# A change to a kernel

A Trainium2 kernel in raw Bass. Each change is traced through the code before it is run; then its result is given, and at the end why.

## The inputs

From the reference program:

~~~python
kernel_name = 'mk_xattn_ffn_d1_seqx_r4_7ac368'
~~~

The reference program's inputs, by name, type and shape:

~~~text
x: float32 [16, 256, 256]
ctx_1024: float32 [16, 256, 256]
mask_1x1xSxS2_ik0: int32 [1, 1, 256, 256]
L0_xattn_Wq_w: float32 [256, 256]
L0_xattn_Wq_b: float32 [256]
L0_xattn_Wk_w: float32 [256, 256]
L0_xattn_Wk_b: float32 [256]
L0_xattn_Wv_w: float32 [256, 256]
L0_xattn_Wv_b: float32 [256]
L0_xattn_Wo_w: float32 [256, 256]
L0_xattn_Wo_b: float32 [256]
L0_ffn_gate_w: float32 [8, 256]
L0_ffn_experts_gate_up: float32 [8, 704, 256]
L0_ffn_experts_down: float32 [8, 256, 352]
L0_ffn_shared_gate_w: float32 [704, 256]
L0_ffn_shared_up_w: float32 [704, 256]
L0_ffn_shared_down_w: float32 [256, 704]
L0_ffn_shared_expert_gate_w: float32 [1, 256]
~~~

## The kernel

This version passes the check below. Parts that the changes do not touch are left out, as marked.

~~~python
import concourse.bass as bass
from concourse import mybir
from contextlib import ExitStack
FP32 = mybir.dt.float32
FP16 = mybir.dt.float16
BF16 = mybir.dt.bfloat16
INT32 = mybir.dt.int32
UINT32 = mybir.dt.uint32
ALU = mybir.AluOpType
ACT = mybir.ActivationFunctionType
AX = mybir.AxisListType
P = 128
D = 256
NB = 16
SEQ = 256
TOK = NB * SEQ
NT = TOK // P
TT = SEQ // P
DC = D // P
H = 16
DK = D // H
NP = H // 2
HG = 4
HP = HG // 2
NE = 8
INTER = 352
NX = NE + 2
IC = [128, 128, 96]
FW = 2 * DC * INTER + len(IC) * D
NC = len(IC)
SHARED = 2 * INTER
TAIL = SHARED - 5 * P
SUP = [(0, 2 * NC), (DC * 2 * NC * P + NC * D, 2 * NC - 1)]
SDOWN = [DC * 2 * NC * P, 2 * FW - NC * D]
UP0 = DC * INTER
DOWN0 = 2 * DC * INTER
ROWS = 48
EPS = 1e-5
MASKED = 2.0 ** 30
SCALE = DK ** -0.5
BLK = 512
NBLK = TOK // BLK
BT = BLK // P
TOPK = 2
NTILE = TOPK * TOK // P + NE - 1
REGION = TOK + P
XROWS = NE * REGION
NG = NE + 1
FILL = 6
BEFORE = 7
CHUNK = 256
STEPS = [(blk, e) for blk in range(NBLK) for e in range(2)]
SW = 2 * 2 * FW
TERMS = ((0, 0), (1, 0), (0, 1))
QUARTERS = ((0, 0), (1, 1), (0, 1), (1, 0))
def merged(n, c):
    return n % 2 == 1 and c == NC - 1
def ups(n, c):
    return (2 * NC - 1) * (n // 2) + NC * (n % 2) + c + 1
class Routing:
    pass
def block_kernel(nc, x, ctx, mask, w_in, bias_in, w_o, ffn_in, gate_in, ident_in, consts_in, tri_in, out, qk_scratch,
                 m_scratch, den_scratch, hT_dram, sw_dram, expert_rows, sorted_out):
    with ExitStack() as life:
        sb = lambda stack, n, s, t: stack.enter_context(nc.sbuf_tensor(n, s, t))
        sem = lambda n: life.enter_context(nc.semaphore(n))
# ... lines 67 to 71 left out
        moe.identh = sb(life, "identh", [P, P], FP16)
# ... lines 73 to 107 left out
        moe.ps_st = [life.enter_context(nc.psum_tensor(f"ps_st{i}", [P, 4 * SEQ], FP32)) for i in range(2)]
        moe.ps_o = life.enter_context(nc.psum_tensor("ps_o", [P, HG * SEQ], FP32))
        moe.ps_m = [life.enter_context(nc.psum_tensor(f"ps_m{i}", [P, 2 * SEQ], FP32)) for i in range(2)]
# ... lines 111 to 118 left out
        moe.ps_d = [moe.ps_o[:, 0:2 * D], moe.ps_o[:, 2 * D:4 * D], moe.ps_m[0][:, :], moe.ps_m[1][:, :]]
# ... lines 120 to 126 left out
        def carve(cols, kind, parts=P):
            width = cols if kind == FP16 else 2 * cols
            at = used[0]
            used[0] += (width + 15) // 16 * 16
            region = moe.qk[0][0:parts, :, :].rearrange("p a t -> p (a t)")[:, at:at + width]
            return region if kind == FP16 else region.bitcast(kind)
# ... lines 133 to 136 left out
        moe.after = carve(NE, INT32)
# ... lines 138 to 142 left out
def attention(nc, sb, sem, xr, fwh, fwl, ident, moe, x, ctx, mask, w_in, bias_in, w_o, ffn_in, gate_in, ident_in,
              consts_in, tri_in, qk_scratch, m_scratch, den_scratch, hT_dram, sw_dram, expert_rows):
    identh, neghalf, gh, gl = moe.identh, moe.neghalf, moe.gh, moe.gl
    ones = moe.tri[:, P:2 * P]
    with ExitStack() as here:
        t = lambda n, s, d: sb(here, n, s, d)
        WA = 3 * DC * D + HP * D
        STAGE = FW // 2
# ... lines 151 to 206 left out
        WQ, WK, WV, WO = 0, DC * D, 2 * DC * D, 3 * DC * D
# ... lines 208 to 244 left out
        ITER = NB + 5
        LATE, AWAY = 1, 2
        LAG_S, LAG_T, LAG_V = 8, 20, 21
# ... lines 248 to 258 left out
        RING = ("mt", "rt", "xt", "ct", "q", "k", "v", "ht", "o", "rk")
        def uses(i, u):
            return [(kind, b) for kind in RING for b in range(NB + 1) if when.get((kind, b)) == 8 * i + u]
        def now(kind, i, u):
            return [b for b in range(NB) if when.get((kind, b)) == 8 * i + u]
# ... lines 264 to 273 left out
        def wait_bank(eng, k):
            if use[k] // 2:
                eng.wait_ge(s_free[use[k] % 2], use[k] // 2)
        def units(i, u):
            g = 8 * i + u
            found = []
            for late in (LAG_S, LAG_T, LAG_V):
                found.append(divmod(g - late, 8) if 0 <= g - late < 8 * NB else None)
            return found
        pair, before = {}, {}
# ... lines 284 to 293 left out
        def wait_pair(eng, k):
            if before[k]:
                eng.wait_ge(s_mx if before[k][0] == "S" else s_e, before[k][1] + 1)
        halves = [(e, part) for e in [NE, NE + 1, *range(NE)] for part in range(2)]
        EXTRA, EXTRA_FROM = len(halves) - NB + 1, 5
# ... lines 299 to 305 left out
        def dividing(i, u):
            g = 8 * i + u - LAG_V - 7
            late = NB - 1
            usual = [(b, g - 8 * b) for b in range(max(0, g // 8 - 1), min(late, g // 8 + 1)) if 0 <= g - 8 * b <= 8]
            return usual + [(late, step) for n, step in enumerate((0, 1, 2, 3, 4, 6, 7)) if g == 8 * late + n]
        def sums_across(eng, b):
            eng.wait_ge(s_oc, b + 1)
            if b:
                eng.wait_ge(s_rw, 32 * b)
            for half, sums in enumerate((oj, odd)):
                eng.dma_start(den[64 * half:64 * half + 64, :],
                              sums[DK:P:32, :].rearrange("j (k c) -> j k c", k=16)).then_inc(s_dr, 16)
        def join(eng, b):
            eng.wait_ge(s_dr, 32 * (b + 1))
            for j in range(4):
                eng.dma_start(oj[32 * j + DK:32 * j + 2 * DK, :], odd[32 * j:32 * j + DK, :]).then_inc(s_join, 16)
        def shares_out(eng, b):
            eng.wait_ge(s_rc, b + 1)
            for half in range(2):
                shares = den_scratch[b, 1, :].rearrange("(j a k c) -> a j k c", a=2, j=4, k=16)[half, :, :, :]
                eng.dma_start(shares, den[64 * half:64 * half + 64, :]).then_inc(s_rw, 16)
        def shares_in(eng, b):
            eng.wait_ge(s_rw, 32 * (b + 1))
            if b:
                eng.wait_ge(s_onl, b)
            shares = den_scratch[b, 1, :].rearrange("(r c) -> r c", c=HP * SEQ)
            eng.dma_start(rb[:, :], shares.unsqueeze(1).broadcast_to([8, DK, HP * SEQ])).then_inc(s_rr, 16)
# ... lines 333 to 339 left out
        FROM, SKIP = 8 * NB + LAG_S, (143, 149, 155)
        filler = dict(zip((g for g in range(FROM, 8 * ITER) if g not in SKIP), queue))
        LAST_T = 8 * NB - 1 + LAG_T
# ... lines 343 to 346 left out
        def filled(i, u):
            return filler.get(8 * i + u)
        def down_to(n, j):
            return (ps_st[0] if n < 2 else ps_o)[:, j * D:(j + 1) * D]
        def taken(i, u, kind):
            found = filler.get(8 * i + u - 1)
            return found[1:] if found and found[0] == kind else None
# ... lines 354 to 361 left out
        ps_g, ps_u, ps_d = moe.ps_g, moe.ps_u, moe.ps_d
# ... lines 363 to 365 left out
        def _(eng):
            xv = x.rearrange("(n p) d -> p n d", p=P)
            cv = ctx.rearrange("(b t p) d -> b p t d", p=P, t=TT)
            def load_c(b):
                if b:
                    eng.wait_ge(s_ct, b)
                eng.dma_start(c32[:, :, :], cv[b, :, :, :]).then_inc(s_c, 16)
# ... lines 373 to 383 left out
            def load_x(n):
                eng.dma_start(xr[:, 4 * n:4 * n + 4, :], xv[:, 4 * n:4 * n + 4, :]).then_inc(s_x[n], 16)
# ... lines 386 to 392 left out
            def load_half(j):
                eng.wait_ge(s_awl, 3 + j)
                if j and halves[j - 1][0] >= NE:
                    e, part = halves[j - 1]
                    cols = slice(part * STAGE, (part + 1) * STAGE)
                    for n, w in enumerate((fwh, fwl)):
                        whole = slice((e - NE) * FW + cols.start, (e - NE) * FW + cols.stop)
                        eng.dma_start(sw_dram[n, :, whole], w[:, place(e), cols]).then_inc(s_sw, 16)
                e, part = halves[j]
                eng.dma_start(aw32[:, :], ffn_in[e, :, part * STAGE:(part + 1) * STAGE]).then_inc(s_fw, 16)
            for i in range(ITER):
                if i != 1:
# ... lines 405 to 479 left out
        def _(eng):
            chain = [0]
            def link(ins):
                chain[0] += 1
                ins.then_inc(s_pch, 1)
                eng.wait_ge(s_pch, chain[0])
            eng.memset(neghalf[:, :], -0.5).then_inc(s_const, 1)
            eng.wait_ge(s_const, 1)
            def power(b):
                eng.wait_ge(s_stat, b + 1)
                if b >= 2:
                    eng.wait_ge(s_xn, b - 1)
                link(eng.tensor_scalar(ve[b % 2][:, :], mv[b % 2][:, :, 1], EPS, None, ALU.add))
                eng.tensor_tensor(rstd[b % 2][:, :], ve[b % 2][:, :], neghalf[:, 0:TT], ALU.pow).then_inc(s_pow, 1)
# ... lines 494 to 508 left out
            def halves_of(j):
                e, part = halves[j]
                pieces = [slice(n * STAGE // 4, (n + 1) * STAGE // 4) for n in range(4)]
                return (e, pieces, *(w[:, place(e), part * STAGE:(part + 1) * STAGE] for w in (fwh, fwl)))
            def high_half(j):
                e, pieces, hi, _ = halves_of(j)
                eng.wait_ge(s_fw, 16 * (j + 1))
                if e == place(NE):
                    eng.wait_ge(s_sw, 16 * 8)
                for cols in pieces:
                    last = eng.tensor_copy(hi[:, cols], aw32[:, cols])
                last.then_inc(s_fwd, 1)
            def low_half(j):
                _, pieces, hi, lo = halves_of(j)
                eng.wait_ge(s_fwd, j + 1)
                for cols in pieces:
                    last = eng.tensor_tensor(lo[:, cols], aw32[:, cols], hi[:, cols], ALU.subtract)
                last.then_inc(s_awl, 1)
# ... lines 527 to 562 left out
            for b in range(ITER - 7, NB):
                eng.wait_ge(s_rh, b + 1)
                eng.wait_ge(s_rl, b + 1)
                scatter(eng, moe, b, hrow[b % 3], expert_rows)
        @block.scalar
        def _(eng):
# ... lines 569 to 595 left out
            for i in range(ITER):
                for u in range(8):
# ... lines 598 to 650 left out
                    if (i, u) == (0, 2):
# ... lines 652 to 661 left out
                        eng.activation(identb[:, :], ident[:, :], ACT.Copy).then_inc(s_idb, 1)
                        eng.activation(identh[:, :], ident[:, :], ACT.Copy).then_inc(s_idb, 1)
                    _, st, pv = units(i, u)
                    if st:
# ... lines 666 to 723 left out
        def _(eng):
            chain = [0]
            def link(ins):
                chain[0] += 1
                ins.then_inc(s_dch, 1)
                eng.wait_ge(s_dch, chain[0])
            def stats(b):
                eng.wait_ge(s_x[b // 2], 16)
                if b >= 2:
                    eng.wait_ge(s_pow, b - 1)
                for tt in range(TT):
                    last = eng.bn_stats(st6[:, tt, :], xr[:, TT * b + tt, :])
                link(last)
                for tt in range(TT):
                    last = eng.bn_aggr(mv[b % 2][:, tt, :], st6[:, tt, :])
                link(last)
                eng.nop().then_inc(s_stat, 1)
            def normalise(b):
                eng.wait_ge(s_pow, b + 1)
                link(eng.tensor_tensor(rsa[:, :], rstd[b % 2][:, :], anyq[:, :], ALU.mult))
                if b:
                    eng.wait_ge(s_xt, b)
                if b >= 6:
                    eng.wait_ge(s_rl, b - 5)
                for tt in range(TT):
                    last = eng.tensor_scalar(xn[:, tt, :], xr[:, TT * b + tt, :], mv[b % 2][:, tt, 0:1],
                                             rsa[:, tt:tt + 1], ALU.subtract, ALU.mult)
                last.then_inc(s_xn, 1)
                eng.wait_ge(s_xn, b + 1)
# ... lines 753 to 795 left out
            def combine_filler(n):
                blk, e = STEPS[n]
                for j in range(BT):
                    if j % 2 == 0:
                        eng.wait_ge(moe.f_dn, 2 * n + j // 2 + 1)
                    if j == 0 and n:
                        eng.wait_ge(moe.f_acc, 2 * n)
                    tile = xr[:, BT * blk + j, :]
                    src = down_to(n, j)
                    last = eng.scalar_tensor_tensor(tile, src, moe.wshared[:, BT * blk + j:BT * blk + j + 1], tile,
                                                    ALU.mult, ALU.add)
                    if j % 2:
                        last.then_inc(moe.f_acc, 1)
            eng.memset(bhl[:, :], 0.0).then_inc(s_ones, 1)
            stats(0)
# ... lines 811 to 937 left out
        def _(eng):
            mm = eng.matmul
            def masks(ps, plain, turned):
                for hh, c in QUARTERS:
                    rows, to = slice(64 * hh, 64 * hh + 64), slice(64 * c, 64 * c + 64)
                    bias = plain if hh == c else turned
                    mm(ps[to, 2 * hh * SEQ:2 * (hh + 1) * SEQ], identb[rows, rows],
                       bias[rows, :].unsqueeze(1).broadcast_to([64, 2, SEQ]), start=True, stop=False)
            def scores(b, n):
# ... lines 947 to 955 left out
                for pp in range(2):
                    for hh, c in QUARTERS:
                        rows = slice(64 * hh, 64 * hh + ROWS)
                        at, first = (2 * hh + pp) * SEQ, qt * P + 64 * c
                        last = mm(ps_s[64 * c:64 * c + 64, at:at + SEQ], qs[b % 3][rows, 2 * hg + pp, first:first + 64],
                                  ks[b % 3][rows, 2 * hg + pp, :], start=False, stop=pp == 1)
                last.then_inc(s_s, 1)
            def scores_t(b, n):
# ... lines 964 to 969 left out
                for pp in range(2):
                    for hh, c in QUARTERS:
                        rows = slice(64 * hh, 64 * hh + ROWS + 1)
                        at, first = (2 * hh + pp) * SEQ, kt * P + 64 * c
                        last = mm(ps_t[64 * c:64 * c + 64, at:at + SEQ], ks[b % 3][rows, 2 * hg + pp, first:first + 64],
                                  qs[b % 3][rows, 2 * hg + pp, :], start=False, stop=pp == 1)
                last.then_inc(s_st, 1)
            def values(b, hg):
# ... lines 978 to 985 left out
                for kt in range(TT):
                    for j in range(4):
                        last = mm(ps_o[32 * j:32 * j + DK + 1, hg * SEQ:(hg + 1) * SEQ], vx[b % 3][:, kt, 4 * hg + j, :],
                                  expo[(8 * b + 2 * hg + kt) % 4][:, 2 * (j % 2) + j // 2, :], start=kt == 0, stop=kt == TT - 1)
                last.then_inc(s_pv, 1)
            def transposes(kind, b, src):
                wait_bank(eng, (kind, b))
                o = bank((kind, b))
                for dc in range(DC):
                    for tt in range(TT):
                        at = dc * SEQ + tt * P
                        last = eng.transpose(o[:, at:at + P], src[:, tt, dc * P:(dc + 1) * P], ident[:, :])
                return last
            def project(kind, b, w0, srcT, ones, bias):
                wait_bank(eng, (kind, b))
                o = bank((kind, b))
                for hh in range(2):
                    oo = o[:, hh * SEQ:(hh + 1) * SEQ]
                    mm(oo, bhl[:, bias * D + hh * P:bias * D + (hh + 1) * P], ones, start=True, stop=False)
                    for dc in range(DC):
                        at = w0 + dc * D + hh * P
                        for wl, xl in TERMS:
                            w = (awh, awl)[wl]
                            last = mm(oo, w[:, at:at + P], srcT[xl][:, dc * SEQ:(dc + 1) * SEQ], start=False,
                                      stop=dc == DC - 1 and xl == 1)
                return last
            def shared_piece(i, u):
                piece = filled(i, u)
                if piece and piece[0] == "up":
# ... lines 1015 to 1022 left out
                    for half, o, s_out in ((0, ps_g[side(k)], moe.f_gd), (1, ps_u[side(k)], moe.f_ud)):
# ... lines 1024 to 1033 left out
                        if behind_down.get(k) is not None:
                            eng.wait_ge(moe.f_acc, 2 * behind_down[k] + half + 1)
                        shared_up(eng, moe, n, c, half, o).then_inc(s_out, 1)
                elif piece:
# ... lines 1038 to 1045 left out
                    else:
                        eng.wait_ge(moe.f_acc, 2 * n)
                    for j in range(BT):
                        last = shared_down(eng, moe, n, j, down_to(n, j), f_hi[n % 2], f_lo[n % 2])
# ... lines 1050 to 1052 left out
            for i in range(ITER):
                for u in range(8):
# ... lines 1055 to 1060 left out
                    for kind, b in uses(i, u):
                        if kind == "o":
                            wait_bank(eng, (kind, b))
                            eng.wait_ge(s_onl, b + 1)
                            for tt in range(TT):
                                o = bank((kind, b))[:, tt * D:(tt + 1) * D]
                                mm(o, ones, bhl[:, 3 * D:4 * D], start=True, stop=False)
                                for hg in range(HP):
                                    for wl, xl in TERMS:
                                        w = (woh, wol)[wl]
                                        last = mm(o, (onh, onl)[xl][:, hg, tt * P:(tt + 1) * P],
                                                  w[:, hg * D:(hg + 1) * D], start=False,
                                                  stop=hg == HP - 1 and xl == 1)
                            last.then_inc(s_o, 1)
                        elif kind == "ht":
# ... lines 1076 to 1121 left out
                        elif kind == "v":
# ... lines 1123 to 1125 left out
                            for tt in range(TT):
                                o = bank((kind, b))[:, tt * D:(tt + 1) * D]
                                mm(o, ones, bhl[:, 2 * D:3 * D], start=True, stop=False)
                                for dc in range(DC):
                                    for wl, xl in TERMS:
                                        w = (awh, awl)[wl]
                                        at = dc * SEQ + tt * P
                                        last = mm(o, cT[xl][:, at:at + P], w[:, WV + dc * D:WV + (dc + 1) * D],
                                                  start=False, stop=dc == DC - 1 and xl == 1)
                            last.then_inc(s_v, 1)
                    if (i, u) == (0, 2):
# ... lines 1137 to 1144 left out
                        for qt in range(TT):
                            last = mm(bank("any")[:, qt * P:(qt + 1) * P], anyq[:, qt:qt + 1].broadcast_to([P, P]), ident[:, :],
                                      start=True, stop=True)
                        last.then_inc(s_anyb, 1)
# ... lines 1149 to 1155 left out
def route(eng, link, moe, b, s_sel):
# ... lines 1157 to 1163 left out
        last = eng.max(moe.best[:, TT * b + tt, :], moe.sc[:, tt, :])
    link(last)
    for tt in range(TT):
        last = eng.max_index(moe.which[:, tt, :], moe.best[:, TT * b + tt, :], moe.sc[:, tt, :])
# ... lines 1168 to 1172 left out
    eng.tensor_tensor(moe.sel[:, b % 2, :, :], moe.chosen[:, 0, :, :], moe.chosen[:, 1, :, :], ALU.add).then_inc(s_sel, 1)
def logits(eng, link, moe, ps, s_sub):
    found = ps[:, 0:16 * TT].rearrange("p (t c) -> p t c", c=16)
    eng.tensor_copy(moe.gate[:, :], found[:, :, NE])
    link(eng.tensor_reduce(moe.top[:, :], found[:, :, 0:NE], axis=AX.X, op=ALU.max))
    eng.tensor_tensor(moe.ex[:, :, :], found[:, :, 0:NE], moe.top[:, :].unsqueeze(2).broadcast_to([P, TT, NE]),
                      ALU.subtract).then_inc(s_sub, 1)
def ranks(eng, moe, ps, b):
    below, ones = moe.tri[:, 0:P], moe.tri[:, P:2 * P]
    first, second = moe.sel[:, b % 2, 0, :], moe.sel[:, b % 2, 1, :]
    eng.matmul(ps[:, 64:72], below, first, start=True, stop=True)
    eng.matmul(ps[:, 72:80], below, second, start=True, stop=False)
    eng.matmul(ps[:, 72:80], ones, first, start=False, stop=True)
    eng.matmul(ps[:, 80:88], ones, first, start=True, stop=False)
    return eng.matmul(ps[:, 80:88], ones, second, start=False, stop=True)
def places(eng, link, moe, ps):
    link(eng.tensor_tensor(moe.place[:, :, :], ps[:, 64:80].rearrange("p (t e) -> p t e", t=TT),
                           moe.base.unsqueeze(1).broadcast_to([P, TT, NE]), ALU.add))
    link(eng.tensor_tensor(moe.base, ps[:, 80:88], moe.base, ALU.add))
def slots_of(eng, link, moe, b):
    rows = slice(TT * b, TT * b + TT)
    link(eng.tensor_tensor(moe.pick[:, :, :, :], moe.chosen[:, :, :, :],
                           moe.place[:, :, :].unsqueeze(1).broadcast_to([P, TOPK, TT, NE]), ALU.mult))
    link(eng.tensor_reduce(moe.slotf[:, :, :], moe.pick[:, :, :, :], axis=AX.X, op=ALU.add))
    eng.tensor_copy(moe.slot[:, :, rows], moe.slotf[:, :, :]).then_inc(moe.s_slot, 1)
def scatter(eng, moe, b, hrow, expert_rows):
    eng.wait_ge(moe.s_slot, b + 1)
    for tt in range(TT):
        for j in range(TOPK):
            n = TT * b + tt
            eng.indirect_dma_start(expert_rows, bass.IndirectOffsetOnAxis(moe.slot[:, j, n:n + 1], 0),
                                   hrow[:, tt, :], None).then_inc(moe.s_sc[b % 3], 16)
def exponentials(eng, moe, b):
    eng.activation(moe.ex[:, :, :], moe.ex[:, :, :], ACT.Exp).then_inc(moe.s_ex, 1)
    eng.activation(moe.wshared[:, TT * b:TT * b + TT], moe.gate[:, :], ACT.Exp, scale=-1.0).then_inc(moe.s_ex, 1)
def transpose_rows(eng, moe, ps, hrow):
    o = ps[:, :].bitcast(FP16)
    for part in range(2 * DC):
        for tt in range(TT):
            at = part * SEQ + tt * P
            last = eng.transpose(o[:, at:at + P], hrow[:, tt, part * P:(part + 1) * P], moe.identh[:, :])
    return last
def router(eng, moe, ps, hT):
    for tt in range(TT):
        for dc in range(DC):
            for wl, xl in TERMS:
                last = eng.matmul(ps[:, 16 * tt:16 * tt + NG], hT[:, xl, dc, tt * P:(tt + 1) * P],
                                  (moe.gh, moe.gl)[wl][:, dc, :], start=dc == 0 and (wl, xl) == (0, 0),
                                  stop=dc == DC - 1 and xl == 1)
    return last
def shared_weights(eng, moe, sw_dram, i):
    cols = slice(i * CHUNK, (i + 1) * CHUNK)
    part = sum(cols.start >= end for end in (SDOWN[0], SUP[1][0], SDOWN[1]))
    eng.dma_start(moe.sw[:, :, cols], sw_dram[:, :, cols].rearrange("l p w -> p l w")).then_inc(moe.f_w[part], 16)
def chunks(part):
    ends = (0, SDOWN[0], SUP[1][0], SDOWN[1], 2 * FW)
    return 16 * ((ends[part + 1] - ends[part]) // CHUNK)
def shared_rows(eng, moe, hT_dram, blk):
    if blk >= 2:
        eng.wait_ge(moe.f_gd, NC * 2 * (blk - 1))
    eng.dma_start(moe.hT[blk % 2][:, :, :, :, :].rearrange("p b l c t -> p b (l c t)"),
                  hT_dram[2 * blk:2 * blk + 2, :, :].rearrange("b p c -> p b c")).then_inc(moe.f_ht[blk % 2], 16)
def shared_gate(eng, link, moe, tiles):
    eng.wait_ge(moe.s_ex, 2 * (tiles[-1] // TT + 1))
    cols = moe.wshared[:, tiles[0]:tiles[-1] + 1]
    link(eng.tensor_scalar(cols, cols, 1.0, None, ALU.add))
    link(eng.reciprocal(cols, cols))
def shared_up(eng, moe, n, c, half, o):
    blk, e = STEPS[n]
    first, blocks = SUP[e]
    col = (blocks // 2 + c) if half else blocks - 1 if merged(n, c) else c
    for dc in range(DC):
        at = first + (dc * blocks + col) * P
        for wl, xl in TERMS:
            last = eng.matmul(o[:, :], moe.sw[:, wl, at:at + P], moe.hT[blk % 2][:, :, xl, dc, :],
                              start=dc == 0 and (wl, xl) == (0, 0), stop=dc == DC - 1 and xl == 1)
    return last
def shared_down(eng, moe, n, j, o, hh, hl):
    e = STEPS[n][1]
    for c in range(NC):
        at = SDOWN[e] + c * D
        for wl, xl in ((0, 0), (1, 0)) if merged(n, c) else TERMS:
            last = eng.matmul(o, (hh, hl)[xl][:, c, j * P:(j + 1) * P], moe.sw[:, wl, at:at + D],
                              start=c == 0 and (wl, xl) == (0, 0),
                              stop=c == NC - 1 and (wl, xl) == ((1, 0) if merged(n, c) else (0, 1)))
    return last
def ffn(nc, sb, sem, xr, fwh, fwl, ident, moe, consts_in, hT_dram, sw_dram, expert_rows, sorted_out, out):
    identh, best, wshared, slot = moe.identh, moe.best, moe.wshared, moe.slot
    if True:
        NGB = 5
        NXG, NHR, NHT, LATER = 4, 3, 4, 3
        carve = moe.carve
        consts = moe.consts
        regions = consts[:, 0:NE]
        tile_starts = consts[:, 2 * NE:2 * NE + NT]
        tile_ids = consts[:, 2 * NE + NT:2 * NE + NT + NTILE]
        zero_row, after = moe.zero_row, moe.after
        prod = carve(TOPK * NT * NE, FP32).rearrange("p (j n e) -> p j n e", j=TOPK, n=NT)
        cmp_ = carve(NE * NT, FP32)
        cross = carve(NTILE * (NE - 1), FP32, 1).rearrange("p (n e) -> p n e", n=NTILE)
        ends = [carve(NE, FP32) for i in range(2)]
        ntl = carve(NE, FP32)
        held = carve(NE, FP32)
        step_up = carve(NE, FP32)
        emapf = carve(NTILE, FP32, 1)
        emap = carve(NTILE, INT32, 1)
        rowsf = carve(NTILE, FP32, 1)
        rowmap = carve(NTILE, INT32, 1)
        norm = moe.xn[:, :, :].rearrange("p t d -> p (t d)")
        slotf, shift, packed = (norm[:, TOPK * NT * i:TOPK * NT * (i + 1)].rearrange("p (j n) -> p j n", j=TOPK) for i in range(3))
        packed = packed.bitcast(UINT32)
        flat_expo = [e[:, :, :].rearrange("p a t -> p (a t)") for e in moe.expo]
        halfs = [e.bitcast(FP16) for e in flat_expo]
        xgT = [halfs[0][:, 2 * D * i:2 * D * (i + 1)].rearrange("p (l c t) -> p l c t", l=2, c=DC) for i in range(NXG)]
        ys = [flat_expo[1][:, D * (i + 1):D * (i + 2)] for i in range(3)]
        ya = [y.rearrange("p (j d) -> p j d", j=TOPK)
              for y in (flat_expo[2][:, 0:2 * D], flat_expo[2][:, 2 * D:4 * D], flat_expo[3][:, 0:2 * D],
                        flat_expo[3][:, 2 * D:4 * D], moe.vx[0][:, 0:2 * D])]
        gs, hf, hh, hl = moe.gs, moe.hf, moe.hh, moe.hl
        ps_g, ps_u, ps_d = moe.ps_g, moe.ps_u, moe.ps_d
        wide = 2 * NC * P
        hr = [halfs[2][:, 0:wide], halfs[2][:, wide:2 * wide], halfs[3][:, 0:wide]]
        hrT = [h.rearrange("p (l c t) -> p l c t", l=2, c=NC)
               for h in (moe.awl[:, 0:wide], moe.awl[:, wide:2 * wide], moe.hl0[:, 0:wide], moe.hl0[:, wide:2 * wide])]
        f_c, f_after = moe.f_c, moe.f_after
        f_pad = sem("f_pad"); f_emap = sem("f_emap")
        f_rows = sem("f_rows")
        f_gd, f_ud, f_si, f_hf, f_hh = moe.f_gd, moe.f_ud, moe.f_si, moe.f_hf, moe.f_hh
        f_hl, f_dn, f_acc = moe.f_hl, moe.f_dn, moe.f_acc
        f_out = sem("f_out")
        f_dch = sem("f_dch")
        r_x = [sem(f"r_x{i}") for i in range(NXG)]
        r_hx = [sem(f"r_hx{i}") for i in range(NHT)]
        r_g = sem("r_g"); r_u = sem("r_u"); r_si = sem("r_si"); r_hf = sem("r_hf")
        r_hh = sem("r_hh"); r_hl = sem("r_hl"); r_y = sem("r_y"); r_ys = sem("r_ys")
        r_pad = sem("r_pad")
        r_st = [sem(f"r_st{i}") for i in range(3)]
        r_ga = [sem(f"r_ga{i}") for i in range(NGB)]
        r_add = sem("r_add")
        block = moe.block
        @block.sync
        def _(eng):
            def load(k):
                if k == 0:
                    eng.wait_ge(f_after, 2)
                    for e in range(NE):
                        end = eng.value_load(after[0:1, e:e + 1], min_val=e * REGION, max_val=e * REGION + TOK)
                        eng.dma_start(expert_rows[bass.ds(end, P), :], zero_row[:, :]).then_inc(f_pad, 16)
                    for i in range(3):
                        eng.wait_ge(moe.s_sc[i], 64 * len(range(i, NB, 3)))
                    eng.wait_ge(f_pad, 16 * NE)
                    eng.wait_ge(f_rows, 1)
                at = eng.value_load(rowmap[0:1, k:k + 1], min_val=0, max_val=XROWS - P)
                if k >= NXG:
                    eng.wait_ge(r_u, k - NXG + 1)
                eng.dma_start_transpose(xgT[k % NXG].rearrange("p l c t -> p (l c) t"),
                                        expert_rows[bass.ds(at, P), :]).then_inc(r_x[k % NXG], 16)
            def turn(k):
                eng.wait_ge(r_hl, k + 1)
                if k >= NHT:
                    eng.wait_ge(r_y, k - NHT + 1)
                eng.dma_start_transpose(hrT[k % NHT].rearrange("p l c t -> p (l c) t"), hr[k % NHR])\
                    .then_inc(r_hx[k % NHT], 16)
            for k in range(NTILE + NXG):
                if k < NTILE:
                    load(k)
                if k >= NXG:
                    turn(k - NXG)
            eng.wait_ge(moe.s_tw, 16 * NB)
            for blk in range(BEFORE // 2 + 1, NBLK):
                shared_rows(eng, moe, hT_dram, blk)
            ov = out.rearrange("(n p) d -> p n d", p=P)
            for n in range(2 * NBLK):
                eng.wait_ge(r_add, 2 * n + 2)
                eng.wait_ge(f_acc, 4 * (n // 2) + 3 + n % 2)
                eng.dma_start(ov[:, 2 * n:2 * n + 2, :], xr[:, 2 * n:2 * n + 2, :]).then_inc(f_out, 16)
            eng.wait_ge(f_out, 16 * 2 * NBLK)
        @block.gpsimd
        def _(eng):
            for k in range(NTILE):
                eng.wait_ge(r_ys, k + 1)
                eng.dma_start(sorted_out[k * P:(k + 1) * P, :], ys[k % 3][:, :]).then_inc(r_st[k % 3], 16)
            for i in range(3):
                eng.wait_ge(r_st[i], 16 * len(range(i, NTILE, 3)))
            eng.wait_ge(f_rows, 2)
            for n in range(NT):
                if n >= NGB:
                    eng.wait_ge(r_add, n - NGB + 1)
                for j in range(2):
                    eng.indirect_dma_start(ya[n % NGB][:, j, :], None, sorted_out,
                                           bass.IndirectOffsetOnAxis(packed[:, j, n:n + 1], 0)).then_inc(r_ga[n % NGB], 16)
        @block.scalar
        def _(eng):
            def shared(n):
                for c in range(NC):
                    k = NC * n + c
                    rows = slice(P - TAIL, P) if merged(n, c) else slice(0, P)
                    eng.wait_ge(f_gd, k + 1)
                    if k >= 2:
                        eng.wait_ge(f_hf, k - 1)
                    eng.activation(gs[k % 2][rows, :], ps_g[k % 2][0:TAIL if merged(n, c) else P, :], ACT.Silu).then_inc(f_si, 1)
                    eng.wait_ge(f_hf, k + 1)
                    if n >= 2:
                        eng.wait_ge(f_dn, 2 * (n - 1))
                    eng.activation(hh[n % 2][rows, c, :], hf[k % 2][rows, :], ACT.Copy).then_inc(f_hh, 1)
            for n in range(FILL, BEFORE):
                shared(n)
            for k in range(NTILE + LATER):
                if k < NTILE:
                    eng.wait_ge(r_g, k + 1)
                    if k >= 2:
                        eng.wait_ge(r_hf, k - 1)
                    else:
                        eng.wait_ge(f_hf, NC * BEFORE)
                    eng.activation(gs[k % 2][:, 0:INTER], ps_g[k % 2][:, 0:INTER], ACT.Silu).then_inc(r_si, 1)
                if 0 <= k - 1 < NTILE:
                    b = k - 1
                    eng.wait_ge(r_hf, b + 1)
                    if b >= NHR:
                        eng.wait_ge(r_hx[(b - NHR) % NHT], 16 * ((b - NHR) // NHT + 1))
                    eng.activation(hr[b % NHR][:, 0:NC * P], hf[b % 2][:, 0:NC * P], ACT.Copy).then_inc(r_hh, 1)
                if 0 <= k - LATER < NTILE:
                    b = k - LATER
                    eng.wait_ge(r_y, b + 1)
                    if b >= 3:
                        eng.wait_ge(r_st[b % 3], 16 * (b // 3))
                    eng.activation(ys[b % 3][:, :], ps_d[2 + b % 2][:, 0:D], ACT.Copy).then_inc(r_ys, 1)
            for n in range(BEFORE, len(STEPS)):
                shared(n)
        @block.vector
        def _(eng):
            chain = [0]
            def link(ins):
                chain[0] += 1
                ins.then_inc(f_dch, 1)
                eng.wait_ge(f_dch, chain[0])
            def tables():
# ... lines 1410 to 1421 left out
                link(eng.tensor_scalar(step_up[:, :], ntl[:, :], -float(P), float(REGION), ALU.mult, ALU.add))
                link(eng.tensor_tensor(cross[:, :, :], ends[at][0:1, 0:NE - 1].unsqueeze(1).broadcast_to([1, NTILE, NE - 1]),
                                       tile_ids[0:1, :].unsqueeze(2).broadcast_to([1, NTILE, NE - 1]), ALU.is_le))
                link(eng.tensor_reduce(emapf[:, :], cross[:, :, :], axis=AX.X, op=ALU.add))
                eng.tensor_copy(emap[:, :], emapf[:, :]).then_inc(f_emap, 1)
                yield
                link(eng.tensor_tensor(cross[:, :, :], cross[:, :, :],
                                       step_up[0:1, 0:NE - 1].unsqueeze(1).broadcast_to([1, NTILE, NE - 1]), ALU.mult))
                link(eng.tensor_reduce(rowsf[:, :], cross[:, :, :], axis=AX.X, op=ALU.add))
                link(eng.scalar_tensor_tensor(rowsf[:, :], tile_ids[0:1, :], float(P), rowsf[:, :], ALU.mult, ALU.add))
# ... lines 1432 to 1449 left out
            def combine(n):
                blk, e = STEPS[n]
                for j in range(BT):
                    if j % 2 == 0:
                        eng.wait_ge(f_dn, 2 * n + j // 2 + 1)
                    if j == 0 and n:
                        eng.wait_ge(f_acc, 2 * n)
                    if j == 0 and added[0] > BT * blk:
                        eng.wait_ge(r_add, min(added[0], BT * (blk + 1)))
                    tile = xr[:, BT * blk + j, :]
                    src = ps_d[2 * (n % 2) + j // 2][:, (j % 2) * D:(j % 2 + 1) * D]
                    last = eng.scalar_tensor_tensor(tile, src, wshared[:, BT * blk + j:BT * blk + j + 1], tile, ALU.mult, ALU.add)
                    if j % 2:
                        last.then_inc(f_acc, 1)
                combined[0] = n + 1
            def shared(n, also=iter(())):
                for c in range(NC):
                    k = NC * n + c
                    rows = slice(P - TAIL, P) if merged(n, c) else slice(0, P)
                    eng.wait_ge(f_si, k + 1)
                    if not merged(n, c):
                        eng.wait_ge(f_ud, ups(n, c))
                    if k >= 2:
                        eng.wait_ge(f_hl, k - 1)
                    up = ps_g if merged(n, c) else ps_u
                    eng.tensor_tensor(hf[k % 2][rows, :], up[k % 2][rows, :], gs[k % 2][rows, :], ALU.mult).then_inc(f_hf, 1)
                    eng.wait_ge(f_hh, k + 1)
                    low = hh[n % 2][0:TAIL, c, :] if merged(n, c) else hl[n % 2][:, c, :]
                    eng.tensor_tensor(low, hf[k % 2][rows, :], hh[n % 2][rows, c, :], ALU.subtract).then_inc(f_hl, 1)
                    next(also, None)
            def gathered(n):
                eng.wait_ge(r_ga[n % NGB], 32 * (n // NGB + 1))
                tile = xr[:, n, :]
                if combined[0] > 2 * (n // BT):
                    eng.wait_ge(f_acc, 2 * min(combined[0], 2 * (n // BT) + 2))
                link(eng.scalar_tensor_tensor(tile, ya[n % NGB][:, 0, :], best[:, n, 0:1], tile, ALU.mult, ALU.add))
                eng.scalar_tensor_tensor(tile, ya[n % NGB][:, 1, :], best[:, n, 1:2], tile, ALU.mult, ALU.add)\
                    .then_inc(r_add, 1)
                added[0] = n + 1
            sorting = tables()
            eng.wait_ge(moe.s_st, 8 * NB)
            next(sorting)
            shared_gate(eng, link, moe, range(2 * TT * FILL - 2 * TT, NT))
            for n in range(FILL, BEFORE):
                shared(n, sorting)
                combine(n - 1)
            combine(BEFORE - 1)
            for i in range(2):
                eng.memset(hf[i][:, INTER:3 * P], 0.0).then_inc(r_pad, 1)
            eng.wait_ge(r_pad, 2)
            for k in range(NTILE + 1):
                if k < NTILE:
                    eng.wait_ge(r_si, k + 1)
                    eng.wait_ge(r_u, k + 1)
                    if k >= 2:
                        eng.wait_ge(r_hl, k - 1)
                    eng.tensor_tensor(hf[k % 2][:, 0:INTER], ps_u[k % 2][:, 0:INTER], gs[k % 2][:, 0:INTER],
                                      ALU.mult).then_inc(r_hf, 1)
                if k % 4 == 3:
                    next(sorting, None)
                if k:
                    b = k - 1
                    eng.wait_ge(r_hh, b + 1)
                    eng.tensor_tensor(hr[b % NHR][:, NC * P:wide], hf[b % 2][:, 0:NC * P], hr[b % NHR][:, 0:NC * P],
                                      ALU.subtract).then_inc(r_hl, 1)
            for n in range(BEFORE, len(STEPS)):
                shared(n)
                if n > BEFORE:
                    combine(n - 1)
                    while added[0] < (4 * (n - BEFORE)):
                        gathered(added[0])
            combine(len(STEPS) - 1)
        @block.tensor
        def _(eng):
            mm = eng.matmul
            def up(n):
                blk, e = STEPS[n]
                if e == 0:
                    eng.wait_ge(moe.f_ht[blk % 2], 16 * (blk // 2 + 1))
                for c in range(NC):
                    k = NC * n + c
                    for half, o, s_out in ((0, ps_g[k % 2], f_gd), (1, ps_u[k % 2], f_ud)):
                        if merged(n, c) and half:
                            continue
                        if n == BEFORE and c < 2:
                            eng.wait_ge(r_hf, NTILE)
                        elif n == FILL and c < 2:
                            eng.wait_ge(f_hf, k - 1)
                        else:
                            eng.wait_ge(f_si if half == 0 and not merged(n - (c < 2), (c + 1) % NC) else f_hf, k - 1)
                        shared_up(eng, moe, n, c, half, o).then_inc(s_out, 1)
            def down(n):
                eng.wait_ge(f_hl, NC * n + NC)
                if n == FILL - 1:
                    eng.wait_ge(moe.s_free[0], moe.ring_uses[0])
                    eng.wait_ge(moe.s_free[1], moe.ring_uses[1])
                eng.wait_ge(f_acc, 2 * (n - 1))
                if n == BEFORE:
                    eng.wait_ge(r_ys, NTILE)
                for j in range(BT):
                    last = shared_down(eng, moe, n, j, ps_d[2 * (n % 2) + j // 2][:, (j % 2) * D:(j % 2 + 1) * D],
                                       hh[n % 2], hl[n % 2])
                    if j % 2:
                        last.then_inc(f_dn, 1)
            for n in range(FILL, BEFORE):
                up(n)
                down(n - 1)
            down(BEFORE - 1)
            expert = [None]
            eng.wait_ge(f_emap, 1)
            experts = {}
            for k in range(NTILE + LATER):
                if k < NTILE:
                    experts[k] = e = eng.value_load(emap[0:1, k:k + 1], min_val=0, max_val=NE - 1)
                    eng.wait_ge(r_x[k % NXG], 16 * (k // NXG + 1))
                    for w0, o, s_out in ((0, ps_g[k % 2], r_g), (UP0, ps_u[k % 2], r_u)):
                        if k >= 2:
                            eng.wait_ge(r_si if w0 == 0 else r_hf, k - 1)
                        else:
                            eng.wait_ge(f_hf, NC * BEFORE)
                        for dc in range(DC):
                            for wl, xl in TERMS:
                                last = mm(o[:, 0:INTER], xgT[k % NXG][:, xl, dc, :],
                                          (fwh, fwl)[wl][:, bass.ds(e, 1), w0 + dc * INTER:w0 + (dc + 1) * INTER],
                                          start=dc == 0 and (wl, xl) == (0, 0), stop=dc == DC - 1 and xl == 1)
                        last.then_inc(s_out, 1)
                if 0 <= k - LATER < NTILE:
                    b = k - LATER
                    eng.wait_ge(r_hx[b % NHT], 16 * (b // NHT + 1))
                    if b >= 2:
                        eng.wait_ge(r_ys, b - 1)
                    else:
                        eng.wait_ge(f_acc, 2 * BEFORE)
                    e = experts.pop(b)
                    for c in range(NC):
                        at = DOWN0 + c * D
                        for wl, xl in TERMS:
                            last = mm(ps_d[2 + b % 2][:, 0:D], hrT[b % NHT][:, xl, c, :],
                                      (fwh, fwl)[wl][:, bass.ds(e, 1), at:at + D],
                                      start=c == 0 and (wl, xl) == (0, 0), stop=c == NC - 1 and xl == 1)
                    last.then_inc(r_y, 1)
            for n in range(BEFORE, len(STEPS)):
                up(n)
                if n > BEFORE:
                    down(n - 1)
            down(len(STEPS) - 1)
def kernel(x, ctx_1024, mask_1x1xSxS2_ik0, L0_xattn_Wq_w, L0_xattn_Wq_b, L0_xattn_Wk_w, L0_xattn_Wk_b,
           L0_xattn_Wv_w, L0_xattn_Wv_b, L0_xattn_Wo_w, L0_xattn_Wo_b, L0_ffn_gate_w, L0_ffn_experts_gate_up,
           L0_ffn_experts_down, L0_ffn_shared_gate_w, L0_ffn_shared_up_w, L0_ffn_shared_down_w,
           L0_ffn_shared_expert_gate_w):
    import numpy as np
    import concourse.bacc as bacc
    from concourse.bass_utils import run_bass_kernel_spmd
    a = np.asarray
    halves = np.concatenate([np.arange(hh * DK + d, D, 2 * DK) for hh in range(2) for d in range(DK)])
    def rows(w):
        return a(w).reshape(DC, P, -1).transpose(1, 0, 2).reshape(P, -1)
    w_in = np.concatenate([rows(a(L0_xattn_Wq_w)[:, halves]), rows(a(L0_xattn_Wk_w)[:, halves]), rows(L0_xattn_Wv_w)], 1)
    bias = np.concatenate([a(L0_xattn_Wq_b)[halves], a(L0_xattn_Wk_b)[halves], a(L0_xattn_Wv_b), a(L0_xattn_Wo_b)])[None]
    w_o = a(L0_xattn_Wo_w).reshape(HP, 2, 4, DK, D).transpose(2, 1, 3, 0, 4).reshape(P, HP * D)
    ffn_w = np.zeros((NX, P, FW), np.float32)
    for e in range(NE):
        ffn_w[e, :, 0:UP0] = rows(a(L0_ffn_experts_gate_up)[e, :INTER].T)
        ffn_w[e, :, UP0:DOWN0] = rows(a(L0_ffn_experts_gate_up)[e, INTER:].T)
        padded = np.zeros((len(IC) * P, D), np.float32)
        padded[0:INTER] = a(L0_ffn_experts_down)[e].T
        ffn_w[e, :, DOWN0:] = padded.reshape(len(IC), P, D).transpose(1, 0, 2).reshape(P, -1)
    gate, up, down = a(L0_ffn_shared_gate_w).T, a(L0_ffn_shared_up_w).T, a(L0_ffn_shared_down_w).T
# ... lines 1618 to 1625 left out
    router = np.concatenate([a(L0_ffn_gate_w), a(L0_ffn_shared_expert_gate_w)]).T
    consts = np.concatenate([np.arange(NE) * REGION, np.arange(NE), np.arange(NT) * P, np.arange(NTILE)]).astype(np.float32)
    consts = np.concatenate([np.broadcast_to(consts, (P, 2 * NE + NT + NTILE)), np.arange(P, dtype=np.float32)[:, None]], 1)
    tri = np.concatenate([np.triu(np.ones((P, P)), 1), np.ones((P, P))], 1).astype(np.float16)
    arrays = {
# ... lines 1631 to 1637 left out
    d = {k: nc.dram_tensor(k, v.shape, mybir.dt.from_np(v.dtype), kind="ExternalInput").ap() for k, v in arrays.items()}
    out = nc.dram_tensor("out_dram", (TOK, D), FP32, kind="ExternalOutput").ap()
    qk_scratch = nc.dram_tensor("qk_scratch", (NB, 2, 2, 2, P, SEQ), FP16, kind="Internal").ap()
    m_scratch = nc.dram_tensor("m_scratch", (NB, H, SEQ), FP16, kind="Internal").ap()
    sw_dram = nc.dram_tensor("sw_dram", (2, P, 2 * FW), FP16, kind="Internal").ap()
    hT_dram = nc.dram_tensor("hT_dram", (NB, P, 2 * DC * SEQ), FP16, kind="Internal").ap()
    den_scratch = nc.dram_tensor("den_scratch", (NB, 2, H * SEQ), FP32, kind="Internal").ap()
    expert_rows = nc.dram_tensor("expert_rows", (XROWS, 2 * D), FP16, kind="Internal").ap()
    sorted_out = nc.dram_tensor("sorted_out", (NTILE * P, D), FP32, kind="Internal").ap()
    block_kernel(nc, d["x_dram"], d["ctx_dram"], d["mask_dram"], d["w_in_dram"], d["bias_dram"], d["w_o_dram"],
                 d["ffn_dram"], d["router_dram"], d["ident_dram"], d["consts_dram"], d["tri_dram"], out, qk_scratch,
                 m_scratch, den_scratch, hT_dram, sw_dram, expert_rows, sorted_out)
    r = run_bass_kernel_spmd(nc, [arrays], core_ids=[0])
    return r.results[0]["out_dram"].reshape(NB, SEQ, D)
~~~

## The check

Each version is built for the chip and then run in the instruction-level simulator with its race detector on. The run must end, and the outputs must be finite and agree with the reference within bounds. A version can fail by a data race, a semaphore race, a deadlock, NaN or inf, wrong values, a read of memory that it has not written, or a refusal by the build. The simulator fills memory that was never written with NaN and refuses most reads of bytes that still belong to an earlier tile.

## Change 1, to the kernel above

~~~diff
--- before.py
+++ after.py
@@ -1260,7 +1260,7 @@
     identh, best, wshared, slot = moe.identh, moe.best, moe.wshared, moe.slot
     if True:
         NGB = 5
-        NXG, NHR, NHT, LATER = 4, 3, 4, 3
+        NHR, NHT, LATER, AHEAD = 3, 4, 3, 2
         carve = moe.carve
         consts = moe.consts
         regions = consts[:, 0:NE]
@@ -1283,13 +1283,15 @@
         packed = packed.bitcast(UINT32)
         flat_expo = [e[:, :, :].rearrange("p a t -> p (a t)") for e in moe.expo]
         halfs = [e.bitcast(FP16) for e in flat_expo]
-        xgT = [halfs[0][:, 2 * D * i:2 * D * (i + 1)].rearrange("p (l c t) -> p l c t", l=2, c=DC) for i in range(NXG)]
+        xg = [halfs[0][:, 2 * D * i:2 * D * (i + 1)] for i in range(3)]
+        xgT = [h.rearrange("p (l c t) -> p l c t", l=2, c=DC) for h in (halfs[0][:, 6 * D:8 * D], halfs[1][:, 0:2 * D])]
         ys = [flat_expo[1][:, D * (i + 1):D * (i + 2)] for i in range(3)]
         ya = [y.rearrange("p (j d) -> p j d", j=TOPK)
               for y in (flat_expo[2][:, 0:2 * D], flat_expo[2][:, 2 * D:4 * D], flat_expo[3][:, 0:2 * D],
                         flat_expo[3][:, 2 * D:4 * D], moe.vx[0][:, 0:2 * D])]
         gs, hf, hh, hl = moe.gs, moe.hf, moe.hh, moe.hl
         ps_g, ps_u, ps_d = moe.ps_g, moe.ps_u, moe.ps_d
+        half_of = lambda ps: ps[:, :].bitcast(FP16)
         wide = 2 * NC * P
         hr = [halfs[2][:, 0:wide], halfs[2][:, wide:2 * wide], halfs[3][:, 0:wide]]
         hrT = [h.rearrange("p (l c t) -> p l c t", l=2, c=NC)
@@ -1301,9 +1303,9 @@
         f_hl, f_dn, f_acc = moe.f_hl, moe.f_dn, moe.f_acc
         f_out = sem("f_out")
         f_dch = sem("f_dch")
-        r_x = [sem(f"r_x{i}") for i in range(NXG)]
+        r_x = [sem(f"r_x{i}") for i in range(3)]
         r_hx = [sem(f"r_hx{i}") for i in range(NHT)]
-        r_g = sem("r_g"); r_u = sem("r_u"); r_si = sem("r_si"); r_hf = sem("r_hf")
+        r_t = sem("r_t"); r_tx = sem("r_tx"); r_g = sem("r_g"); r_u = sem("r_u"); r_si = sem("r_si"); r_hf = sem("r_hf")
         r_hh = sem("r_hh"); r_hl = sem("r_hl"); r_y = sem("r_y"); r_ys = sem("r_ys")
         r_pad = sem("r_pad")
         r_st = [sem(f"r_st{i}") for i in range(3)]
@@ -1323,21 +1325,20 @@
                     eng.wait_ge(f_pad, 16 * NE)
                     eng.wait_ge(f_rows, 1)
                 at = eng.value_load(rowmap[0:1, k:k + 1], min_val=0, max_val=XROWS - P)
-                if k >= NXG:
-                    eng.wait_ge(r_u, k - NXG + 1)
-                eng.dma_start_transpose(xgT[k % NXG].rearrange("p l c t -> p (l c) t"),
-                                        expert_rows[bass.ds(at, P), :]).then_inc(r_x[k % NXG], 16)
+                if k >= 3:
+                    eng.wait_ge(r_t, k - 2)
+                eng.dma_start(xg[k % 3][:, :], expert_rows[bass.ds(at, P), :]).then_inc(r_x[k % 3], 16)
             def turn(k):
                 eng.wait_ge(r_hl, k + 1)
                 if k >= NHT:
                     eng.wait_ge(r_y, k - NHT + 1)
                 eng.dma_start_transpose(hrT[k % NHT].rearrange("p l c t -> p (l c) t"), hr[k % NHR])\
                     .then_inc(r_hx[k % NHT], 16)
-            for k in range(NTILE + NXG):
+            for k in range(NTILE + AHEAD):
                 if k < NTILE:
                     load(k)
-                if k >= NXG:
-                    turn(k - NXG)
+                if k >= AHEAD:
+                    turn(k - AHEAD)
             eng.wait_ge(moe.s_tw, 16 * NB)
             for blk in range(BEFORE // 2 + 1, NBLK):
                 shared_rows(eng, moe, hT_dram, blk)
@@ -1497,6 +1498,13 @@
             for i in range(2):
                 eng.memset(hf[i][:, INTER:3 * P], 0.0).then_inc(r_pad, 1)
             eng.wait_ge(r_pad, 2)
+            def transposed(k):
+                eng.wait_ge(r_t, k + 1)
+                if k >= 2:
+                    eng.wait_ge(r_u, k - 1)
+                eng.tensor_copy(xgT[k % 2][:, :, :, :],
+                                half_of(ps_d[0])[:, 0:4 * P].rearrange("p (l c t) -> p l c t", l=2, c=DC)).then_inc(r_tx, 1)
+            transposed(0)
             for k in range(NTILE + 1):
                 if k < NTILE:
                     eng.wait_ge(r_si, k + 1)
@@ -1505,6 +1513,8 @@
                         eng.wait_ge(r_hl, k - 1)
                     eng.tensor_tensor(hf[k % 2][:, 0:INTER], ps_u[k % 2][:, 0:INTER], gs[k % 2][:, 0:INTER],
                                       ALU.mult).then_inc(r_hf, 1)
+                if k + 1 < NTILE:
+                    transposed(k + 1)
                 if k % 4 == 3:
                     next(sorting, None)
                 if k:
@@ -1556,12 +1566,25 @@
                 down(n - 1)
             down(BEFORE - 1)
             expert = [None]
+            def rows_T(k):
+                eng.wait_ge(r_x[k % 3], 16 * (k // 3 + 1))
+                if k:
+                    eng.wait_ge(r_tx, k)
+                else:
+                    eng.wait_ge(f_acc, 2 * BEFORE)
+                for part in range(2):
+                    for dc in range(DC):
+                        at = part * DC + dc
+                        last = eng.transpose(half_of(ps_d[0])[:, at * P:(at + 1) * P],
+                                             xg[k % 3][:, at * P:(at + 1) * P], identh[:, :])
+                last.then_inc(r_t, 1)
             eng.wait_ge(f_emap, 1)
             experts = {}
+            rows_T(0)
             for k in range(NTILE + LATER):
                 if k < NTILE:
                     experts[k] = e = eng.value_load(emap[0:1, k:k + 1], min_val=0, max_val=NE - 1)
-                    eng.wait_ge(r_x[k % NXG], 16 * (k // NXG + 1))
+                    eng.wait_ge(r_tx, k + 1)
                     for w0, o, s_out in ((0, ps_g[k % 2], r_g), (UP0, ps_u[k % 2], r_u)):
                         if k >= 2:
                             eng.wait_ge(r_si if w0 == 0 else r_hf, k - 1)
@@ -1569,10 +1592,12 @@
                             eng.wait_ge(f_hf, NC * BEFORE)
                         for dc in range(DC):
                             for wl, xl in TERMS:
-                                last = mm(o[:, 0:INTER], xgT[k % NXG][:, xl, dc, :],
+                                last = mm(o[:, 0:INTER], xgT[k % 2][:, xl, dc, :],
                                           (fwh, fwl)[wl][:, bass.ds(e, 1), w0 + dc * INTER:w0 + (dc + 1) * INTER],
                                           start=dc == 0 and (wl, xl) == (0, 0), stop=dc == DC - 1 and xl == 1)
                         last.then_inc(s_out, 1)
+                if k + 1 < NTILE:
+                    rows_T(k + 1)
                 if 0 <= k - LATER < NTILE:
                     b = k - LATER
                     eng.wait_ge(r_hx[b % NHT], 16 * (b // NHT + 1))
~~~

### Trace

1. Hunks in order.
   - Constants: `NXG` goes; `AHEAD = 2` arrives.
   - Buffers: three row buffers `xg` in `halfs[0][:, 0:6*D]`; two `xgT` in `halfs[0][:, 6*D:8*D]` and `halfs[1][:, 0:2*D]`; lambda `half_of`.
   - Semaphores: `r_x` shrinks from 4 to 3; `r_t` and `r_tx` are new.
   - Sync: the DMA transpose in `load` becomes a plain `dma_start` gated by `r_t`; `turn` trails by 2, not 4.
   - Vector: `transposed(k)` copies `ps_d[0]` (as FP16) to `xgT[k % 2]`.
   - Tensor: `rows_T(k)` does four PE transposes into `ps_d[0]`; the up matmuls wait `r_tx` and read `xgT[k % 2]`.

2. Leftover names: does a printed line still use `NXG`? Its uses were the `xgT` list, `r_x`, `load`, the sync loop, and the PE wait and operand. All are replaced. `r_x` is now indexed `k % 3` in both `load` and `rows_T`.

3. Bytes. D = 256. `xg[0..2]` take FP16 columns 0..1535 of `halfs[0]`; `xgT[0]` takes 1536..2047, the same end the four old buffers reached. `xgT[1]` takes bytes 0..1023 of `expo[1]`. `ys[0]` is `flat_expo[1][:, D:2*D]`, FP32 columns 256..511, so it begins at byte 1024. The two touch without overlap. `hr` and `ya` lie in `expo[2]`, `expo[3]` and `vx[0]`. Whether a left-out line of `block_kernel` or `tables` also names the first 1024 bytes of `expo[1]` cannot be seen.

4. Layout. The old DMA gave `xgT[p, a, t] = row[t, a*P + p]` with a = (l c). The new code transposes `xg[k % 3][:, at*P:(at+1)*P]` to PSUM columns `at*P:(at+1)*P` with `at = part*DC + dc`, so 0, 1, 2, 3. The copy views 512 columns as `(l c t)`. The indices agree, and all 512 columns read have been written.

5. Legality. The transpose takes FP16 rows and FP16 `identh`, and writes FP16 into a bitcast bank. The PSUM page of the Trainium skill states that transposes write the input dtype and that a 2-byte transpose lands correctly when pairs are aligned words at unit step; 128 columns starting at multiples of 128 satisfy that. Four outputs use 1024 bytes of one 2 KiB bank. The same page says such a transpose clears the bank's bits and overwrites, which loses nothing because nothing accumulates there meanwhile. The vector copy has one PSUM input and an SBUF output. The plain load moves [128, 512] FP16 into [128, 512] FP16 with no cast, which suits the sync queue.

6. Who else holds `ps_d[0]` = `ps_o[:, 0:512]`? Expert downs use `ps_d[2 + b % 2]`, that is `ps_m`. Before them `combine(6)` reads `ps_d[0]` and `ps_d[1]`. `rows_T(0)` waits `f_acc >= 14`; seven combines with two increments each give 14 only after the last read. Afterwards `down(8)` writes `ps_d[0]`, but the PE has by then waited `r_tx >= 71` at k = 70, so the last copy is done.

7. The single PSUM buffer. `rows_T(k)` for k > 0 waits `r_tx >= k`, so copy k-1 is finished. `transposed(k)` waits `r_t >= k + 1`, and that increment sits on the fourth transpose. The tensor engine page says matmuls complete in program order, so all four have landed. PE and vector never share the bank at one time.

8. `xg` slots. Load 3 writes slot 0 after `r_t >= 1`, meaning tile 0 has been transposed. Load 40 writes slot 1 after `r_t >= 38`, so tile 37, which is slot 1. Load 70 waits 68, covering tile 67, also slot 1. `rows_T(40)` waits `r_x[1] >= 16*14 = 224`; loads 1, 4, ..., 40 are 14. Load 43 cannot be issued until `rows_T(40)` has passed that wait, so only one DMA is in flight per semaphore and no increment can be met early.

9. `xgT` slots. `transposed(2)` waits `r_u >= 1`: tile 0's up matmuls, issued after its gate ones, are complete. `transposed(40)` waits 39, covering tile 38. The matmuls of tile k wait `r_tx >= k + 1`. First writes to the old `expo` bytes are behind `r_t`, which comes after every attention matmul on the in-order PE. First loads into `xg` keep the waits on `f_after`, `s_sc`, `f_pad` and `f_rows`, and write a subset of the bytes the old loads wrote.

10. Does starting close into a circle? Vector now blocks in `transposed(0)` on `r_t >= 1`, hence on load 0, hence on `f_rows >= 1` and `f_after >= 2`. Vector previously blocked on `r_si >= 1`, which needed the same load, at the same point in its stream with the same number of `next(sorting)` calls behind it. The `tables` lines are partly left out, but the demand on them is unchanged. The second `f_rows` is needed by gpsimd only after every store.

11. Steady state at PE trip k = 40. `rows_T(41)` needs load 41, issued after `turn(38)`, which needs `r_hl >= 39` and `r_y >= 35`. `r_hl` 39 comes in vector trip 39, which needs `r_u >= 40` and `r_t >= 41`: PE trip 39 gives both, because `rows_T(40)` stands in that trip. Vector trip 39 also needs `r_hh >= 39`, given in scalar trip 39 before its `ys` copy; scalar needs `r_g >= 40`, again PE trip 39. `r_y` 35 is down 34 at PE trip 37. No demand points at PE trip 40 or later.

12. The remainder of PE trip 40: down 37 needs `turn(37)`, which sync issues in its trip 39, before load 40. It also needs `r_ys >= 36`, from scalar trip 38. With `AHEAD = 4` the turn would have come at sync trip 41, behind load 41; here it comes sooner. At the tail, `rows_T` stops at 70, `transposed` at 70, loads at 70, and sync trips 71 and 72 issue turns 69 and 70, which PE trips 72 and 73 use.

13. Is an earlier `turn` dangerous for its buffers? `turn(k)` still waits `r_hl >= k + 1`, and for k >= 4 `r_y >= k - 3`. `hrT[2]` lies in `hl0`, last read by `down(6)`, which finished before `f_acc` 14 and so before any `r_hl`. `hr` reuse still waits `r_hx` of tile b-3. Transposing DMAs here remain on the sync queue alone, so no second transpose stream appears.

14. Semaphores grow by one net (three `r_x` for four, plus two). The total is not visible; nothing printed suggests a full set.

15. Weighing. The riskiest new access is the reuse of the single bank `ps_d[0]` by PE and vector; `eng.wait_ge(r_tx, k)` paired with `eng.wait_ge(r_t, k + 1)` closes it, with `f_acc` at entry. The second risk is an unseen alias on `expo[1]` bytes 0..1023. No ordering, layout or cycle fault was found, so the forecast is a pass.

Verdict before the run: it passes the check (chance of passing: 92 in 100).

### Result

The version passed the check. It also gave the right result on a Trainium2 chip.

## Why change 1 passed

A near version deadlocked:

~~~text
DeadlockException: Deadlock detected!
simulate(): machine quiescent with 6 timeline(s) still parked — deadlock:
  Core 0: DVE is stuck at I-13449 (TensorCopy, kernel.py:1505): r_t (Sem227) is 1 and must be >= 2. Everything found on this core that adds to it has run; PE I-14591 (Matmult, kernel.py:1578) is the last in program order.
  Core 0: ACT is stuck at I-12569 (EventSemaphore, just before kernel.py:1388): r_g (Sem229) is 1 and must be >= 2. PE I-14680 (Matmult, kernel.py:1595) would add 1, but comes 10 instructions after I-14658, where PE is stuck; 69 more instructions would add to it.
[cut]
~~~

From that version to this one:

~~~diff
--- before.py
+++ after.py
@@ -1597,4 +1597,6 @@
                                           start=dc == 0 and (wl, xl) == (0, 0), stop=dc == DC - 1 and xl == 1)
                         last.then_inc(s_out, 1)
+                if k + 1 < NTILE:
+                    rows_T(k + 1)
                 if 0 <= k - LATER < NTILE:
                     b = k - LATER
~~~

The change replaces a DMA transpose by a handshake between two engines, so each tile needs its own PE transpose as well as its own vector copy. Tile 0 gets one from `rows_T(0)` before the loop. Every later tile depends on `if k + 1 < NTILE: rows_T(k + 1)` inside the PE loop, which mirrors `transposed(k + 1)` on the vector engine.

The near version differs only by the absence of those two lines. `rows_T(0)` then raises `r_t` to 1 and nothing raises it again. The message shows this: the vector copy waits for `r_t` to be at least 2, the value `eng.wait_ge(r_t, k + 1)` asks for at k = 1, and "everything found on this core that adds to it has run". `r_tx` therefore cannot reach 2. The PE is likely stuck at `eng.wait_ge(r_tx, k + 1)` in trip 1; its own entry is cut. The scalar engine is parked on `r_g` at least 2, whose increment the message places 10 instructions behind the point where the PE is stuck.

With the lines present, trip k issues the transposes of tile k + 1 after its own up matmuls, before trip k + 1 waits for the copy. The deciding rule comes from the code and the message: each awaited value needs an increment that can still run.

The trace in hindsight. The forecast was right. Step 11 decided it: the vector wait for `r_t` 41 is met because "`rows_T(40)` stands in that trip", PE trip 39, and that is the call the near version lacks. Step 7 closed the bank hand-over with `r_tx >= k` and `r_t >= k + 1`.

The counts of 71 tiles, `f_acc` 14, `r_x[1]` 224 and the sync tail at trips 71 and 72 recount correctly.

Step 3 (other users of the first 1024 bytes of `expo[1]`), step 10 (the left-out lines of `tables`) and step 14 (the semaphore total) rested on unseen lines. The simulator pass settles all three for the check. The chip run shows a right result there.

To carry over. When a DMA transpose is replaced by a PE transpose plus an evacuating copy, count the producer calls per tile against the consumer waits, the call before the loop and those inside it. Check that each call is issued before the first wait on its engine that depends on it.
